# A change to a kernel

A Trainium2 kernel in raw Bass. Each change is traced through the code before it is run; then its result is given, and at the end why.

## The inputs

From the reference program:

~~~python
kernel_name = 'mk_xattn_ffn_d1_seqx_r4_7d4b97'
~~~

The reference program's inputs, by name, type and shape:

~~~text
x: float32 [4, 1024, 256]
ctx_1024: float32 [4, 77, 256]
mask_BxS2_bk0: bool [4, 77]
L0_xattn_Wq: float32 [256, 256]
L0_xattn_bq: float32 [256]
L0_xattn_Wk: float32 [256, 256]
L0_xattn_bk: float32 [256]
L0_xattn_Wv: float32 [256, 256]
L0_xattn_bv: float32 [256]
L0_xattn_Wo: float32 [256, 256]
L0_xattn_bo: float32 [256]
L0_ffn_Wr: float32 [256, 8]
L0_ffn_W1: float32 [8, 256, 1024]
L0_ffn_W2: float32 [8, 1024, 256]
~~~

## The kernel

This version passes the check below. Parts that the changes do not touch are left out, as marked.

~~~python
from contextlib import ExitStack
import numpy as np
import concourse.bass as bass
from concourse import mybir
from concourse.alu_op_type import AluOpType as ALU
F32 = mybir.dt.float32
BF16 = mybir.dt.bfloat16
I32 = mybir.dt.int32
U8 = mybir.dt.uint8
ACT = mybir.ActivationFunctionType
AX = mybir.AxisListType
P = 128
B, S, D = 4, 1024, 256
H = 16
DH = D // H
SK = 77
E, FF = 8, 1024
TOK = B * S
CAP = int(1.25 * TOK / E)
KD = D // P
HH = H // KD
HQ = HH // 2
TPG = 4
GT = TPG * P
NG = TOK // GT
GPB = S // GT
CH = -(-HH * SK // P)
PAD = (CH * P - HH * SK)
FC = FF // P
SC = CAP // P
MIN_TILES = 2
BANK = 512
ROW = D + 4
MEAN, RSTD, GATE, TOKEN = D, D + 1, D + 2, D + 3
EPS = 1e-5
MASKED = -3.0e38
FAR = 65536.0
GPI = 2
def wait(eng, sem, value):
    if isinstance(value, int) and value <= 0:
        return
    eng.wait_ge(sem, value)
class Stage:
    def __init__(self, pair, parity):
        self.pair, self.parity = pair, parity
    def count(self, per, more=0):
        if isinstance(self.pair, int):
            return per * (GPI * self.pair + self.parity) + more
        return self.pair * (GPI * per) + (per * self.parity + more)
    def turns(self, per, more=0):
        return self.pair * per + more
def pipeline(eng, step):
    def at(g):
        return Stage(g // GPI, g % GPI) if 0 <= g < NG else None
    def peeled(g):
        step(at(g + 1), at(g), at(g - 1), at(g - 2))
    for g in range(-1, GPI):
        peeled(g)
    with eng.Fori(1, NG // GPI - 1) as pair:
        for par in range(GPI):
            stages = []
            for lag in (-1, 0, 1, 2):
                q = (par - lag) % GPI
                stages.append(Stage(pair + (par - lag - q) // GPI, q))
            step(*stages)
    for g in range(NG - GPI, NG + 2):
        peeled(g)
def experts(eng, step):
    step(Stage(0, 0), Stage(0, 1))
    step(Stage(0, 1), Stage(1, 0))
    with eng.Fori(1, E // GPI - 1) as pair:
        step(Stage(pair, 0), Stage(pair, 1))
        step(Stage(pair, 1), Stage(pair + 1, 0))
    step(Stage(E // GPI - 1, 0), Stage(E // GPI - 1, 1))
    step(Stage(E // GPI - 1, 1), None)
def windows_of(tiles):
    windows = -(-tiles * P // BANK)
    return tiles * P // windows, windows
def skipped_too(c, tiles):
    return 1 if c < tiles - 1 else SC - tiles + 1
def xattn_moe(nc, x, ctxT, mask, wqT, bq, wkT, bk, wvT, bv, woT, bo, wr, w1, w2, out):
    ctx = ExitStack()
    with ctx:
        def sb(name, shape, dt=F32):
            return ctx.enter_context(nc.sbuf_tensor(name, shape, dt))
        def sem(name):
            return ctx.enter_context(nc.semaphore(name))
        slots_dram = nc.dram_tensor("slot_rows", (E * CAP, ROW), F32, kind="Internal").ap()
        ident = sb("ident", [P, P])
        before = sb("before", [P, P], BF16)
        ones = sb("ones", [P, P], BF16)
        headmask = sb("headmask", [P, HH])
        zeros = sb("zeros", [P, ROW])
        token_no = sb("token_no", [P, TOK // P])
        rank = sb("rank", [P, TPG, E])
        neg_half = sb("neg_half", [P, TPG])
        wq_sb = sb("wq_sb", [P, KD, D])
        wk_sb = sb("wk_sb", [P, KD, D])
        wv_sb = sb("wv_sb", [P, KD, D])
        wo_sb = sb("wo_sb", [P, KD, D])
        wr_sb = sb("wr_sb", [P, KD, P])
        bq_sb = sb("bq_sb", [P, KD])
        bk_sb = sb("bk_sb", [P, KD])
        bv_sb = sb("bv_sb", [P, D])
        bo_sb = sb("bo_sb", [P, D])
        ctx_sb = sb("ctx_sb", [P, KD, B * SK])
        mask_u8 = sb("mask_u8", [1, B * SK], U8)
        mask_row = sb("mask_row", [P, B, HQ * SK], BF16)
        x_sb = sb("x_sb", [P, TOK // P, D])
        kT = sb("kT", [P, KD, B * SK])
        kblk_mem = sb("kblk_mem", [P, B * KD * HH * SK])
        v_nat = sb("v_nat", [SK, B, D])
        vblk_mem = sb("vblk_mem", [P, B * KD * CH * P])
        v_now = sb("v_now", [P, KD * CH, P])
        xn = sb("xn", [P, TPG, D])
        xnT = sb("xnT", [P, KD, GT])
        qT = [sb(f"qT{i}", [P, KD, GT]) for i in range(GPI)]
        probs = [sb(f"probs{i}", [P, H * SK + PAD]) for i in range(2)]
        rowmax = sb("rowmax", [P, 2, H])
        sums = sb("sums", [P, TPG, H])
# ... lines 121 to 128 left out
        base = sb("base", [P, TPG, D])
# ... lines 130 to 155 left out
        kflat = kblk_mem[:, :].rearrange("p (b m c) -> p b m c", b=B, m=KD)
# ... lines 157 to 172 left out
        sc_ps = ctx.enter_context(nc.psum_tensor("sc_ps", [P, 4, 512], F32))
        pt = [ctx.enter_context(nc.psum_tensor(f"pt{i}", [P, 512], F32)) for i in range(2)]
        wk = [ctx.enter_context(nc.psum_tensor(f"wk{i}", [P, 512], F32)) for i in range(2)]
        scores = sc_ps[:, :, 0:HQ * SK].rearrange("p q (h k) -> p q h k", h=HQ)
        kv_loaded = sem("kv_loaded")
# ... lines 178 to 186 left out
        y_sent = [sem(f"y_sent{i}") for i in range(GPI)]
        consts_set = sem("consts_set")
        consts_cut = sem("consts_cut")
        mask_ready = sem("mask_ready")
        kT_ps = sem("kT_ps")
        kT_ready = sem("kT_ready")
        kblk_ready = sem("kblk_ready")
        v_ps = sem("v_ps")
        v_nat_ready = sem("v_nat_ready")
# ... lines 196 to 199 left out
        rstd1_step = sem("rstd1_step")
        rstd1_ready = sem("rstd1_ready")
        xn_ready = sem("xn_ready")
        xb_ready = sem("xb_ready")
        xnT_ps = sem("xnT_ps")
        xnT_ready = sem("xnT_ready")
        q_ps = sem("q_ps")
        q_ready = sem("q_ready")
        scores_ready = sem("scores_ready")
        rowmax_ready = sem("rowmax_ready")
        shifted = sem("shifted")
        probs_ready = sem("probs_ready")
        sums_ready = sem("sums_ready")
        rsum_ready = sem("rsum_ready")
        probsT_ps = sem("probsT_ps")
        probsT_ready = sem("probsT_ready")
        rsum_wide_ready = sem("rsum_wide_ready")
        rsumT_ps = sem("rsumT_ps")
        attn_ps = sem("attn_ps")
# ... lines 219 to 258 left out
        V_PARTS = KD * (HH + sum(1 for h in range(HH) if h * SK // P != ((h + 1) * SK - 1) // P))
        ATTN_W_LOADS = 5
        KV_LOADS = 6
        def group(s, j=0, n=TPG):
            if isinstance(s.pair, int):
                t = TPG * (GPI * s.pair + s.parity) + j
                return slice(t, t + n)
            return bass.ds(s.pair * (GPI * TPG) + (TPG * s.parity + j), n)
        def by_tiles(eng, e, body):
            if isinstance(e.pair, int):
                n = GPI * e.pair + e.parity
                cell = tiles_used[0:1, n:n + 1]
            else:
                cell = tiles_used[0:1, bass.ds(e.pair * GPI + e.parity, 1)]
            used = eng.value_load(cell, min_val=MIN_TILES, max_val=SC)
            for tiles in range(MIN_TILES, SC + 1):
                with eng.If(used == tiles):
                    body(tiles)
        block = ctx.enter_context(nc.Block())
        waits_passed = sem("waits_passed")
        def wait_alone(eng, sem, value):
            wait(eng, sem, value)
            if not isinstance(value, int):
                eng.sem_inc(waits_passed, 1)
        @block.sync
        def _(sp):
            def load_x(s):
                wait(sp, x_loaded[s.parity], s.turns(16))
                sp.dma_start(x_sb[:, group(s), :], x_tiles[:, group(s), :]).then_inc(x_loaded[s.parity], 16)
            sp.sem_inc(base_stored, 16)
# ... lines 289 to 292 left out
            sp.dma_start(wo_sb[:, :, :], woT.rearrange("(k p) n -> p k n", p=P)).then_inc(w_attn_loaded, 16)
            sp.dma_start(bo_sb[:, :], bo.rearrange("(a n) -> a n", a=1).broadcast_to([P, D])).then_inc(w_attn_loaded, 16)
            sp.wait_ge(consts_set, 1)
            sp.dma_start(wr_sb[:, :, 0:E], wr.rearrange("(k p) e -> p k e", p=P)).then_inc(w_attn_loaded, 16)
            with sp.Fori(1, NG // GPI) as pair:
# ... lines 298 to 301 left out
            for h in range(HH):
                r = h * SK
                while r < (h + 1) * SK:
# ... lines 305 to 310 left out
                    r = end
            sp.wait_ge(consts_set, 1)
            sp.dma_start(slots_dram.rearrange("(p s) r -> p s r", p=P),
                         zeros[:, None, :].broadcast_to([P, E * CAP // P, ROW])).then_inc(slots_zeroed, 16)
            def load_weights(e, number):
                sp.dma_start(w1_sb[e.parity], w1[number].rearrange("e (k p) f -> p (e k) f", p=P)).then_inc(w_loaded[e.parity], 16)
                sp.dma_start(w2_sb[e.parity], w2[number].rearrange("e (c p) d -> p (e c) d", p=P)).then_inc(w_loaded[e.parity], 16)
            def step(nxt, cur, prev, old):
                number = GPI * old.pair + old.parity if old and isinstance(old.pair, int) else None
                if number == NG - 3:
                    sp.wait_ge(v_now_ready, B)
                    load_weights(Stage(0, 0), slice(0, 1))
                if number == NG - 2:
                    sp.wait_ge(scores_ready, TOK // P)
                    load_weights(Stage(0, 1), slice(1, 2))
                if number == NG - 1:
                    for par in range(GPI):
                        sp.wait_ge(rows_sent[par], 16 * TOK // P // GPI)
                    for par in range(GPI):
                        load_slots(Stage(0, par))
                if old:
                    wait(sp, base_ready, old.count(1, 2))
                    sp.dma_start(out_tiles[:, group(old), :], base[:, :, :]).then_inc(base_stored, 16)
            def load_slots(e):
                if isinstance(e.pair, int):
                    n = (GPI * e.pair + e.parity) * CAP
                    src = slots_dram[n:n + CAP, :]
                else:
                    src = slots_dram[bass.ds(e.pair * (GPI * CAP) + e.parity * CAP, CAP), :]
                wait(sp, y_ready, e.count(SC, -SC))
                sp.dma_start(srow[e.parity], src.rearrange("(s p) r -> p s r", p=P)).then_inc(srow_loaded[e.parity], 16)
            pipeline(sp, step)
            with sp.Fori(1, E // GPI) as pair:
                for par in range(GPI):
                    e = Stage(pair, par)
                    load_slots(e)
                    wait(sp, y_ps, e.count(SC, -SC))
                    load_weights(e, bass.ds(pair * GPI + par, 1))
            sp.wait_ge(base_stored, 16 * (NG + 1))
        @block.gpsimd
        def _(pool):
            pool.sem_inc(rows_free, GPI)
            pool.sem_inc(scales_ready, 1)
            pool.memset(zeros[:, :], 0.0)
            pool.memset(wr_sb[:, :, :], 0.0).then_inc(consts_set, 1)
            pool.memset(ident[:, :], 1.0)
            pool.memset(before[:, :], 1.0)
            pool.memset(ones[:, :], 1.0)
            pool.memset(headmask[:, :], 1.0)
            pool.memset(taken[:, :], 0.0).then_inc(taken_ready, 1)
            pool.memset(neg_half[:, :], -0.5)
            for q in probs:
                pool.memset(q[:, H * SK:], 0.0)
            pool.memset(mask_row[:, :, :], 0.0).then_inc(consts_set, 1)
            pool.wait_ge(consts_set, 2)
            pool.affine_select(out=ident[:, :], in_=ident[:, :], compare_op=ALU.is_equal, fill=0.0,
                               base=0, pattern=[[-1, P]], channel_multiplier=1)
            pool.affine_select(out=before[:, :], in_=before[:, :], compare_op=ALU.is_gt, fill=0.0,
                               base=0, pattern=[[1, P]], channel_multiplier=-1)
            pool.iota(token_no[:, :], [[P, TOK // P]], base=1, channel_multiplier=1,
                      allow_small_or_imprecise_dtypes=True)
            pool.iota(rank[:, :, :], [[0, TPG], [-1, E]], base=E, channel_multiplier=0,
                      allow_small_or_imprecise_dtypes=True)
            pool.affine_select(out=headmask[:, :], in_=headmask[:, :], compare_op=ALU.is_ge, fill=0.0,
                               base=0, pattern=[[-DH, HH]], channel_multiplier=1).then_inc(consts_cut, 1)
# ... lines 376 to 378 left out
            def inverse_std(s, var, moments, y, yy, result, step, steps, mv):
                def then(k, ins):
                    ins.then_inc(step, 1)
                    (wait_alone if k == 4 else wait)(pool, step, s.count(steps, k))
                wait_alone(pool, moments, s.count(1, 1))
                then(1, pool.tensor_scalar(var[:, :], mv[:, :, 1], EPS, None, ALU.add))
                then(2, pool.tensor_tensor(y[:, :], var[:, :], neg_half[:, :], ALU.pow))
                then(3, pool.tensor_tensor(yy[:, :], y[:, :], y[:, :], ALU.mult))
                then(4, pool.tensor_tensor(yy[:, :], yy[:, :], var[:, :], ALU.mult))
                then(5, pool.tensor_scalar(yy[:, :], yy[:, :], -0.5, 1.5, ALU.mult, ALU.add))
                return pool.tensor_tensor(result, y[:, :], yy[:, :], ALU.mult)
            def rstd_first(s):
                wait(pool, xn_ready, s.count(1))
                inverse_std(s, var1, moments1, y1, yy1, rstd1[:, :], rstd1_step, 5, mv1).then_inc(rstd1_ready, 1)
            def spread_rsum(s):
                wait(pool, rsum_ready, s.count(1, 1))
                wait_alone(pool, rsumT_ps, s.count(KD))
                pool.tensor_copy(rsum_wide[:, :, :].rearrange("p t (h d) -> p t h d", h=H),
                                 rsum[:, :, :, None].broadcast_to([P, TPG, H, DH])).then_inc(rsum_wide_ready, 1)
            def add_output_bias(s):
                wait(pool, xn_ready, s.count(1, 1))
                pool.tensor_tensor(x_sb[:, group(s), :], x_sb[:, group(s), :],
                                   bo_sb[:, None, :].broadcast_to([P, TPG, D]), ALU.add).then_inc(xb_ready, 1)
            def second_rstd(s):
                r = rows[s.parity]
                inverse_std(s, var2, moments2, y2, yy2, rstd2[:, :], rstd2_step, 8, mv2).then_inc(rstd2_step, 1)
                wait_alone(pool, rstd2_step, s.count(8, 6))
                pool.tensor_copy(r[:, :, RSTD], rstd2[:, :]).then_inc(rstd2_step, 1)
                pool.tensor_copy(r[:, :, MEAN], mv2[:, :, 0]).then_inc(rstd2_step, 1)
            def base_scales(s):
                r = rows[s.parity]
                wait_alone(pool, base_ready, s.count(1, 1))
                pool.tensor_scalar(drop[:, :], keep[:, :], 1.0, None, ALU.subtract).then_inc(base_step, 1)
                pool.wait_ge(base_step, s.count(2, 1))
                pool.tensor_tensor(drs[:, :], drop[:, :], r[:, :, RSTD], ALU.mult).then_inc(base_step, 1)
                wait_alone(pool, base_step, s.count(2, 2))
                pool.tensor_scalar(scale_b[:, :], drs[:, :], -1.0, 1.0, ALU.mult, ALU.add)
                pool.tensor_tensor(shift_b[:, :], drs[:, :], r[:, :, MEAN], ALU.mult).then_inc(scales_ready, 1)
            def dispatch(s):
                wait_alone(pool, route_ready, s.count(1, 1))
                for j in range(TPG):
                    pool.indirect_dma_start(slots_dram, bass.IndirectOffsetOnAxis(ap=slot[s.parity][:, j:j + 1], axis=0),
                                            rows[s.parity][:, j, :], None, bounds_check=E * CAP - 1,
                                            oob_is_err=False).then_inc(rows_sent[s.parity], 16)
            def step(nxt, cur, prev, old):
                if prev and old is None:
                    pool.wait_ge(slots_zeroed, 16)
                if prev:
                    spread_rsum(prev)
                if nxt:
                    rstd_first(nxt)
                if cur is None and nxt:
                    for b in range(B):
                        for m in range(KD):
                            if b == 0 and m == 0:
                                pool.wait_ge(kT_ready, KD)
                            pool.tensor_tensor(
                                kblk[:, b, m, :, :],
                                kT[:, m, b * SK:(b + 1) * SK][:, None, :].broadcast_to([P, HH, SK]),
                                headmask[:, :][:, :, None].broadcast_to([P, HH, SK]), ALU.mult).then_inc(kblk_ready, 1)
                    pool.memset(vblk_mem[:, :], 0.0).then_inc(vblk_zeroed, 1)
                    pool.wait_ge(w_attn_loaded, 16 * ATTN_W_LOADS)
                if nxt:
                    add_output_bias(nxt)
                if prev:
                    second_rstd(prev)
                if old:
                    dispatch(old)
                    base_scales(old)
                    wait(pool, rows_sent[old.parity], old.turns(16 * TPG, 16 * TPG))
                    pool.sem_inc(rows_free, 1)
            pipeline(pool, step)
            pool.wait_ge(base_stored, 16 * (NG + 1))
            def send_rows(e, following):
                for c in range(SC):
                    if c == 0:
                        wait(pool, dest_ready, e.count(1, 1))
                    wait_alone(pool, y_ready, e.count(SC, c + 1))
                    pool.indirect_dma_start(out_rows, bass.IndirectOffsetOnAxis(ap=dest[e.parity][:, c:c + 1], axis=0),
                                            y_sb[e.parity][:, c, :], None, bounds_check=TOK - 1,
                                            oob_is_err=False).then_inc(y_sent[e.parity], 16)
            experts(pool, send_rows)
            for par in range(GPI):
                pool.wait_ge(y_sent[par], 16 * SC * E // GPI)
        @block.scalar
        def _(act):
            act.dma_start(ctx_sb[:, :, :], ctxT.rearrange("(k p) n -> p k n", p=P)).then_inc(kv_loaded, 16)
            act.dma_start(wk_sb[:, :, :], wkT.rearrange("(k p) n -> p k n", p=P)).then_inc(kv_loaded, 16)
            act.dma_start(bk_sb[:, :], bk[:, :]).then_inc(kv_loaded, 16)
            act.dma_start(wv_sb[:, :, :], wvT.rearrange("(k p) n -> p k n", p=P)).then_inc(kv_loaded, 16)
            act.dma_start(bv_sb[:, :], bv.rearrange("(a n) -> a n", a=1).broadcast_to([P, D])).then_inc(kv_loaded, 16)
            act.dma_start(mask_u8[:, :], mask.rearrange("(a b) k -> a (b k)", a=1)).then_inc(kv_loaded, 16)
            act.sem_inc(base_ready, 1)
            act.wait_ge(w_attn_loaded, 16 * ATTN_W_LOADS)
            def copy_xnT(s):
                for e in range(KD):
                    wait(act, xnT_ps, s.count(KD, e + 1))
                    act.copy(xnT[:, e, :], wk[e][:, :]).then_inc(xnT_ready, 1)
            def bias_queries(s):
                for m in range(KD):
                    wait(act, q_ps, s.count(KD, m + 1))
                    act.activation(qT[s.parity][:, m, :], wk[m][:, :], ACT.Identity,
                                   bias=bq_sb[:, m:m + 1]).then_inc(q_ready, 1)
            def exponentials(s, j):
                wait(act, shifted, s.count(TPG, j + 1))
                act.activation(probs[j % 2][:, 0:H * SK], probs[j % 2][:, 0:H * SK], ACT.Exp).then_inc(probs_ready, 1)
            def copy_probsT(s, j):
                for r, (c0, n) in enumerate(((0, 4), (4, 4), (8, 2))):
                    wait(act, probsT_ps, s.count(3 * TPG, 3 * j + r + 1))
                    act.copy(probsT[s.parity][:, c0:c0 + n, j * P:(j + 1) * P],
                             pt[r % 2][:, 0:n * P].rearrange("p (c q) -> p c q", c=n)).then_inc(probsT_ready, 1)
            def copy_attn(s, m):
                wait(act, attn_ps, s.count(KD, m + 1))
                wait(act, attnT_ready, s.count(KD, m - 1))
                act.copy(attnU[:, m, :], wk[0][:, :]).then_inc(attnU_ready, 1)
            def place_values(s):
                if isinstance(s.pair, int):
                    src = vblk[:, s.pair, :, :]
                else:
                    src = vblk[:, bass.ds(s.pair, 1), :, :].rearrange("p b c n -> p (b c) n")
                wait(act, v_placed, 16 * V_PARTS)
                wait(act, attn_ps, s.count(KD))
                act.copy(v_now[:, :, :], src).then_inc(v_now_ready, 1)
            def rows_without_expert(s):
                wait(act, scales_ready, s.count(1, 2))
                wait(act, base_stored, s.count(16, 16))
                for j in range(TPG):
                    last = act.activation(base[:, j, :], rows[s.parity][:, j, 0:D], ACT.Identity,
                                          bias=shift_b[:, j:j + 1], scale=scale_b[:, j:j + 1])
                last.then_inc(base_ready, 1)
            def copy_tT(s):
                for k in range(KD):
                    wait(act, tT_ps, s.count(KD, k + 1))
                    act.copy(tT[:, k, :], wk[k][:, :]).then_inc(tT_ready, 1)
            def step(nxt, cur, prev, old):
                if old:
                    copy_tT(old)
                if prev:
                    copy_probsT(prev, TPG - 1)
                if cur:
                    exponentials(cur, 0)
                if prev:
                    copy_attn(prev, 0)
                if old:
                    wait(act, lgT_ps, old.count(1, 1))
                    act.copy(lgT[:, :], wk[1][:, :]).then_inc(lgT_ready, 1)
                if cur:
                    copy_probsT(cur, 0)
                    exponentials(cur, 1)
                if prev:
                    copy_attn(prev, 1)
                if old:
                    wait(act, lsh_ready, old.count(1, 1))
                    act.activation(lexp[:, :, :], lsh[:, :, :], ACT.Exp).then_inc(lexp_ready, 1)
                if cur:
                    copy_probsT(cur, 1)
                    exponentials(cur, 2)
                if nxt:
                    copy_xnT(nxt)
                if cur:
                    copy_probsT(cur, 2)
                    exponentials(cur, 3)
                if nxt:
                    bias_queries(nxt)
                if cur and cur.parity == 0:
                    place_values(cur)
                if old:
                    rows_without_expert(old)
            pipeline(act, step)
            def copy_tT_slots(e):
                wait(act, tT_slots_ps, e.count(3, 1))
                act.copy(tT_slots[:, 0, 0:4 * P], pt[0][:, :]).then_inc(tT_slots_ready, 1)
                wait(act, tT_slots_ps, e.count(3, 2))
                act.copy(tT_slots[:, 1, 0:4 * P], pt[1][:, :]).then_inc(tT_slots_ready, 1)
                wait(act, tT_slots_ps, e.count(3, 3))
                act.copy(tT_slots[:, :, 4 * P:5 * P],
                         pt[0][:, 0:KD * P].rearrange("p (k s) -> p k s", k=KD)).then_inc(tT_slots_ready, 1)
            copy_tT_slots(Stage(0, 0))
            act.wait_ge(tiles_ready, 1)
            def rectify_hidden(e, following):
                def rectify(tiles):
                    n, windows = windows_of(tiles)
                    for f in range(0, FC, 3 - windows):
                        part = windows * f
                        wait(act, hidden_ps, e.count(2 * FC, 2 // windows * (part + 1)))
                        act.activation(hidden[:, f, 0:n], sc_ps[:, part % 4, 0:n],
                                       ACT.Relu).then_inc(hidden_ready[0], 3 - windows)
                by_tiles(act, e, rectify)
                if following:
                    copy_tT_slots(following)
            experts(act, rectify_hidden)
        @block.vector
        def _(dve):
            dve.wait_ge(kv_loaded, 16 * KV_LOADS)
            dve.wait_ge(consts_set, 2)
            dve.tensor_scalar(mask_row[0:1, :, :].rearrange("p b (h k) -> p b h k", h=HQ),
                              mask_u8[:, :].rearrange("p (b k) -> p b k", b=B)[:, :, None, :].broadcast_to([1, B, HQ, SK]),
                              MASKED, None, ALU.mult).then_inc(mask_ready, 1)
            for m in range(KD):
                dve.wait_ge(kT_ps, m + 1)
                dve.tensor_scalar(kT[:, m, :], wk[m][:, 0:B * SK], bk_sb[:, m:m + 1], float(DH) ** -0.5,
                                  ALU.add, ALU.mult).then_inc(kT_ready, 1)
            for i in range(B // 2):
                dve.wait_ge(v_ps, i + 1)
                dve.tensor_tensor(v_nat[:, 2 * i:2 * i + 2, :], pt[i][0:SK, :].rearrange("p (b n) -> p b n", b=2),
                                  bv_sb[0:SK, None, :].broadcast_to([SK, 2, D]), ALU.add).then_inc(v_nat_ready, 1)
            def first_moments(s):
                wait(dve, x_loaded[s.parity], s.turns(16, 16))
                wait(dve, moments1, s.count(1))
                for j in range(TPG):
                    last = dve.bn_stats(bn1[:, j, :], x_sb[:, group(s, j, 1), :].rearrange("p a d -> p (a d)"))
                last.then_inc(bn1_done, 1)
                wait_alone(dve, bn1_done, s.count(1, 1))
                for j in range(TPG):
                    last = dve.bn_aggr(mv1[:, j, :], bn1[:, j, :])
                last.then_inc(moments1, 1)
            def first_norm(s):
                wait(dve, rstd1_ready, s.count(1, 1))
                wait(dve, xnT_ps, s.count(KD))
                for j in range(TPG):
                    last = dve.tensor_scalar(xn[:, j:j + 1, :], x_sb[:, group(s, j, 1), :], mv1[:, j, 0:1], rstd1[:, j:j + 1],
                                             ALU.subtract, ALU.mult)
                last.then_inc(xn_ready, 1)
            def shift_scores(s, j):
                m = rowmax[:, j % 2, :]
                wait(dve, scores_ready, s.count(TPG, j + 1))
                dve.tensor_reduce(m, scores, AX.X, ALU.max).then_inc(rowmax_ready, 1)
                wait(dve, rowmax_ready, s.count(TPG, j + 1))
                wait(dve, probsT_ps, s.count(3 * TPG, 3 * (j - 1)))
                dve.tensor_tensor(probs[j % 2][:, 0:H * SK].rearrange("p (q h k) -> p q h k", q=4, h=HQ), scores,
                                  m.rearrange("p (q h) -> p q h", q=4)[:, :, :, None].broadcast_to([P, 4, HQ, SK]),
                                  ALU.subtract).then_inc(shifted, 1)
            def sum_probs(s, j):
                wait(dve, probs_ready, s.count(TPG, j + 1))
                if j == 0:
                    wait(dve, rsum_ready, s.count(1))
                dve.tensor_reduce(sums[:, j, :], probs[j % 2][:, 0:H * SK].rearrange("p (h k) -> p h k", h=H),
                                  AX.X, ALU.add).then_inc(sums_ready, 1)
            def invert_sums(s):
                wait(dve, sums_ready, s.count(TPG, TPG))
                wait(dve, rsum_wide_ready, s.count(1))
                dve.reciprocal(rsum[:, :, :], sums[:, :, :]).then_inc(rsum_ready, 1)
            def normalise_attn(s, m):
                wait(dve, attnU_ready, s.count(KD, m + 1))
                wait(dve, rsumT_ps, s.count(KD, m + 1))
                wait(dve, proj_ps, s.count(2))
                dve.tensor_tensor(attnT[:, m, :], attnU[:, m, :], pt[1 - m][:, :], ALU.mult).then_inc(attnT_ready, 1)
            def add_residual(s):
                r = rows[s.parity]
                wait(dve, xb_ready, s.count(1, 1))
                wait(dve, rows_free, s.count(1, 1))
                wait(dve, base_ready, s.count(1))
                for h in range(2):
                    wait(dve, proj_ps, s.count(2, h + 1))
                    dve.tensor_tensor(r[:, 2 * h:2 * h + 2, 0:D], wk[h][:, :].rearrange("p (t d) -> p t d", t=2),
                                      x_sb[:, group(s, 2 * h, 2), :], ALU.add).then_inc(x1_ready, 1)
            def second_moments(s):
                r = rows[s.parity]
                wait(dve, x1_ready, s.count(2, 2))
                wait(dve, t_ready, s.count(1))
                for j in range(TPG):
                    last = dve.bn_stats(bn2[:, j, :], r[:, j, 0:D])
                last.then_inc(bn2_done, 1)
                wait_alone(dve, bn2_done, s.count(1, 1))
                for j in range(TPG):
                    last = dve.bn_aggr(mv2[:, j, :], bn2[:, j, :])
                last.then_inc(moments2, 1)
            def second_norm(s):
                r = rows[s.parity]
                wait(dve, rstd2_step, s.count(8, 8))
                wait(dve, tT_ps, s.count(KD))
                for j in range(TPG):
                    last = dve.tensor_scalar(t_sb[:, j, :], r[:, j, 0:D], r[:, j, MEAN:MEAN + 1], r[:, j, RSTD:RSTD + 1],
                                             ALU.subtract, ALU.mult)
                last.then_inc(t_ready, 1)
            def choose(s):
                def then(k, ins):
                    ins.then_inc(choice_step, 1)
                    dve.wait_ge(choice_step, s.count(3, k))
# ... lines 658 to 667 left out
            def place(s):
                def then(k, ins):
                    ins.then_inc(place_step, 1)
                    dve.wait_ge(place_step, s.count(3, k))
                r = rows[s.parity]
                wait(dve, prefix_ps, s.count(1, 1))
                dve.tensor_tensor(posm[:, :, :], wk[1][:, 0:TPG * E].rearrange("p (t e) -> p t e", t=TPG),
                                  onehot[:, :, :], ALU.mult).then_inc(posm_ready, 1)
                dve.tensor_reduce(group_taken[:, :], onehot[:, :, :].rearrange("p t e -> p e t"), AX.X, ALU.add)
                wait(dve, lexp_ready, s.count(1, 1))
                dve.tensor_reduce(esum[:, :], lexp[:, :, :], AX.X, ALU.add)
                wait(dve, scales_ready, s.count(1, 1))
                then(1, dve.tensor_scalar(first[:, :], cmax[:, :], float(-CAP), float(E * CAP), ALU.mult, ALU.add))
                dve.tensor_tensor(taken[:, :], taken[:, :], group_taken[:, :], ALU.add).then_inc(taken_ready, 1)
                dve.reciprocal(pmax[:, :], esum[:, :])
                then(2, dve.tensor_reduce(pos[:, :], posm[:, :, :], AX.X, ALU.add))
                dve.tensor_scalar(keep[:, :], pos[:, :], float(CAP), None, ALU.is_lt)
                dve.tensor_scalar(past[:, :], pos[:, :], float(CAP), FAR, ALU.is_ge, ALU.mult)
                then(3, dve.tensor_tensor(slotf[:, :], first[:, :], pos[:, :], ALU.add))
                dve.tensor_tensor(slot[s.parity][:, :], slotf[:, :], past[:, :], ALU.add)
                dve.tensor_tensor(r[:, :, GATE], pmax[:, :], keep[:, :], ALU.mult)
                dve.tensor_copy(r[:, :, TOKEN], token_no[:, group(s)]).then_inc(route_ready, 1)
            def step(nxt, cur, prev, old):
                if cur:
                    shift_scores(cur, 0)
                if prev:
                    sum_probs(prev, TPG - 1)
                    invert_sums(prev)
                if nxt:
                    first_moments(nxt)
                if cur:
                    shift_scores(cur, 1)
                    sum_probs(cur, 0)
                if prev:
                    normalise_attn(prev, 0)
                if old:
                    choose(old)
                if prev:
                    normalise_attn(prev, 1)
                if nxt:
                    first_norm(nxt)
                if cur:
                    shift_scores(cur, 2)
                    sum_probs(cur, 1)
                if old:
                    place(old)
                if prev:
                    add_residual(prev)
                    second_moments(prev)
                if cur:
                    shift_scores(cur, 3)
                    sum_probs(cur, 2)
                if prev:
                    second_norm(prev)
            pipeline(dve, step)
            def normalise_slots(e):
                r = srow[e.parity]
                wait(dve, srow_loaded[e.parity], e.turns(16, 16))
                wait(dve, tT_slots_ps, e.count(3))
                for c in range(SC):
                    last = dve.tensor_scalar(t_slots[:, c, :], r[:, c, 0:D], r[:, c, MEAN:MEAN + 1], r[:, c, RSTD:RSTD + 1],
                                             ALU.subtract, ALU.mult)
                last.then_inc(t_slots_ready, 1)
                wait(dve, y_sent[e.parity], e.turns(16 * SC))
                wait(dve, dest_ready, e.count(1))
                dve.tensor_scalar(empty[:, :], r[:, :, TOKEN], 0.0, FAR, ALU.is_equal, ALU.mult).then_inc(empty_ready, 1)
                dve.wait_ge(empty_ready, e.count(1, 1))
                dve.scalar_tensor_tensor(dest[e.parity][:, :], r[:, :, TOKEN], -1.0, empty[:, :],
                                         ALU.add, ALU.add).then_inc(dest_ready, 1)
            dve.wait_ge(totals_ps, 1)
            tiles_before = None
            for i, full in enumerate(range(MIN_TILES, SC)):
# ... lines 740 to 742 left out
                else:
                    dve.wait_ge(tiles_step, i)
                    last = dve.scalar_tensor_tensor(result[:, :], wk[0][:, 0:E], float(full * P), tiles_before[:, :],
                                                    ALU.is_gt, ALU.add)
                last.then_inc(tiles_ready if full == SC - 1 else tiles_step, 1)
                tiles_before = result
            dve.wait_ge(tiles_ready, 1)
            normalise_slots(Stage(0, 0))
            def expert_step(e, following):
                def rectify_and_weigh(tiles):
                    n, windows = windows_of(tiles)
                    for f in range(2 - windows, FC, 3 - windows):
# ... lines 755 to 758 left out
                        dve.tensor_scalar(hidden[:, f, (windows - 1) * n:windows * n], sc_ps[:, part % 4, 0:n],
                                          0.0, None, ALU.max).then_inc(hidden_ready[1], 3 - windows)
                    for c in range(tiles):
                        wait(dve, y_ps, e.count(SC, c + 1))
                        dve.scalar_tensor_tensor(y_sb[e.parity][:, c, :], wk[(SC * e.parity + c) % 2][:, 0:D],
                                                 srow[e.parity][:, c, GATE:GATE + 1], srow[e.parity][:, c, 0:D],
                                                 ALU.mult, ALU.add).then_inc(y_ready, skipped_too(c, tiles))
                by_tiles(dve, e, rectify_and_weigh)
            experts(dve, expert_step)
        @block.tensor
        def _(pe):
            pe.wait_ge(kv_loaded, 16 * KV_LOADS)
            for m in range(KD):
                for k in range(KD):
# ... lines 773 to 776 left out
                for k in range(KD):
                    last = pe.matmul(pt[b // 2][0:SK, (b % 2) * D:(b % 2 + 1) * D], ctx_sb[:, k, b * SK:(b + 1) * SK],
                                     wv_sb[:, k, :], start=(k == 0), stop=(k == KD - 1))
                if b % 2:
                    last.then_inc(v_ps, 1)
            pe.wait_ge(consts_cut, 2)
            pe.wait_ge(kT_ready, KD)
            pe.wait_ge(v_nat_ready, B // 2)
            pe.wait_ge(w_attn_loaded, 16 * ATTN_W_LOADS)
            pe.wait_ge(mask_ready, 1)
            def transpose_xn(s):
                wait(pe, xn_ready, s.count(1, 1))
                wait(pe, x1_ready, s.count(2, -2))
                wait(pe, q_ready, s.count(KD))
                for k in range(KD):
                    for j in range(TPG):
                        last = pe.transpose(wk[k][:, j * P:(j + 1) * P], xn[:, j, k * P:(k + 1) * P], ident[:, :])
                    last.then_inc(xnT_ps, 1)
            def queries(s):
                wait(pe, xnT_ready, s.count(KD, KD))
                for m in range(KD):
                    for k in range(KD):
                        last = pe.matmul(wk[m][:, :], wq_sb[:, k, m * P:(m + 1) * P], xnT[:, k, :],
                                         start=(k == 0), stop=(k == KD - 1))
                    last.then_inc(q_ps, 1)
            def score(s, j):
                if j == 0:
                    wait(pe, q_ready, s.count(KD, KD))
                if isinstance(s.pair, int):
                    mrow, krow = mask_row[:, s.pair, :], kflat[:, s.pair, :, :]
                else:
                    mrow = mask_row[:, bass.ds(s.pair, 1), :].rearrange("p b c -> p (b c)")
                    krow = kflat[:, bass.ds(s.pair, 1), :, :].rearrange("p b m c -> p (b m) c")
                wait(pe, shifted, s.count(TPG, j))
                for q in range(4):
                    m, c = q // 2, (q % 2) * HQ * SK
                    pe.matmul(sc_ps[:, q, 0:HQ * SK], ones[:, :], mrow, start=True, stop=False)
                    last = pe.matmul(sc_ps[:, q, 0:HQ * SK], qT[s.parity][:, m, j * P:(j + 1) * P],
                                     krow[:, m, c:c + HQ * SK], start=False, stop=True)
                last.then_inc(scores_ready, 1)
            def transpose_probs(s, j):
                wait(pe, probs_ready, s.count(TPG, j + 1))
                if j == 1:
                    wait(pe, attnT_ready, s.count(KD))
                for r, (c0, n) in enumerate(((0, 4), (4, 4), (8, 2))):
                    wait(pe, probsT_ready, s.count(3 * TPG, 3 * j + (1 if r == 2 else 0)))
                    for i in range(n):
                        m, c = (c0 + i) // CH, (c0 + i) % CH
                        at = m * HH * SK + c * P
                        last = pe.transpose(pt[r % 2][:, i * P:(i + 1) * P], probs[j % 2][:, at:at + P], ident[:, :])
                    last.then_inc(probsT_ps, 1)
            def transpose_rsum(s, running):
                wait(pe, rsum_wide_ready, s.count(1, 1))
                wait(pe, probsT_ready, s.count(3 * TPG, 3 * TPG + (3 if running else 0)))
                for m in range(KD):
                    for j in range(TPG):
                        last = pe.transpose(pt[1 - m][:, j * P:(j + 1) * P], rsum_wide[:, j, m * P:(m + 1) * P], ident[:, :])
                    last.then_inc(rsumT_ps, 1)
            def weigh_values(s, m):
                if m == 0:
                    wait(pe, probsT_ready, s.count(3 * TPG, 3 * TPG))
                    wait(pe, v_now_ready, s.turns(1, 1))
                    wait(pe, tT_ready, s.count(KD))
                else:
                    wait(pe, attnU_ready, s.count(KD, 1))
                for c in range(CH):
                    last = pe.matmul(wk[0][:, :], v_now[:, m * CH + c, :], probsT[s.parity][:, m * CH + c, :],
                                     start=(c == 0), stop=(c == CH - 1))
                last.then_inc(attn_ps, 1)
            def project(s):
                wait(pe, attnT_ready, s.count(KD, KD))
                for h in range(2):
                    if h == 1:
                        wait(pe, posm_ready, s.count(1))
                    for j in range(2):
                        for m in range(KD):
                            last = pe.matmul(wk[h][:, j * D:(j + 1) * D], attnT[:, m, (2 * h + j) * P:(2 * h + j + 1) * P],
                                             wo_sb[:, m, :], start=(m == 0), stop=(m == KD - 1))
                    last.then_inc(proj_ps, 1)
            def transpose_t(s, ahead):
                wait(pe, t_ready, s.count(1, 1))
                wait(pe, q_ready, s.count(KD, KD + ahead * KD))
                for k in range(KD):
                    for j in range(TPG):
                        last = pe.transpose(wk[k][:, j * P:(j + 1) * P], t_sb[:, j, k * P:(k + 1) * P], ident[:, :])
                    last.then_inc(tT_ps, 1)
            def router_logits(s):
                wait(pe, tT_ready, s.count(KD, KD))
                for k in range(KD):
                    last = pe.matmul(wk[1][:, :], wr_sb[:, k, :], tT[:, k, :], start=(k == 0), stop=(k == KD - 1))
                last.then_inc(lgT_ps, 1)
            def transpose_logits(s):
                wait(pe, lgT_ready, s.count(1, 1))
                for j in range(TPG):
                    last = pe.transpose(wk[1][:, j * P:(j + 1) * P], lgT[:, j * P:(j + 1) * P], ident[:, :])
                last.then_inc(logits_ps, 1)
            def count_before(s):
                wait(pe, onehot_ready, s.count(1, 1))
                wait(pe, taken_ready, s.count(1, 1))
                dst = wk[1][:, 0:TPG * E]
                pe.matmul(dst, before[:, :], onehot[:, :, :], start=True, stop=False)
                for j in range(TPG):
                    pe.matmul(wk[1][:, j * E:(j + 1) * E], ones[:, :], taken[:, :], start=False, stop=False)
                for j in range(1, TPG):
                    for i in range(j):
                        last = pe.matmul(wk[1][:, j * E:(j + 1) * E], ones[:, :], onehot[:, i, :], start=False,
                                         stop=(j == TPG - 1 and i == j - 1))
                last.then_inc(prefix_ps, 1)
            def step(nxt, cur, prev, old):
                if cur:
                    if cur.parity == 0:
                        wait(pe, kblk_ready, cur.turns(KD, KD))
                    score(cur, 0)
                if old:
                    transpose_t(old, 2 if cur else 1 if prev else 0)
                if prev:
                    transpose_probs(prev, TPG - 1)
                    weigh_values(prev, 0)
                if old:
                    router_logits(old)
                if cur:
                    score(cur, 1)
                    transpose_probs(cur, 0)
                if old:
                    transpose_logits(old)
                if prev:
                    transpose_rsum(prev, cur is not None)
                    weigh_values(prev, 1)
                if cur:
                    score(cur, 2)
                if old:
                    count_before(old)
                if cur:
                    transpose_probs(cur, 1)
                if prev:
                    project(prev)
                if cur:
                    score(cur, 3)
                if nxt:
                    transpose_xn(nxt)
                if cur:
                    transpose_probs(cur, 2)
                if nxt:
                    queries(nxt)
            pipeline(pe, step)
            def transpose_slots(e):
# ... lines 923 to 931 left out
                last.then_inc(tT_slots_ps, 1)
            pe.wait_ge(taken_ready, NG + 1)
            pe.wait_ge(x1_ready, 2 * NG)
            pe.matmul(wk[0][:, 0:E], ones[:, :], taken[:, :], start=True, stop=True).then_inc(totals_ps, 1)
            transpose_slots(Stage(0, 0))
            pe.wait_ge(tiles_ready, 1)
            def expert_step(e, following):
                def products(tiles):
# ... lines 940 to 953 left out
                    for c in range(tiles):
# ... lines 955 to 958 left out
                        last.then_inc(y_ps, skipped_too(c, tiles))
                wait(pe, w_loaded[e.parity], e.turns(32, 32))
                wait(pe, tT_slots_ready, e.count(3, 3))
                by_tiles(pe, e, products)
            experts(pe, expert_step)
def kernel(x, ctx_1024, mask_BxS2_bk0, L0_xattn_Wq, L0_xattn_bq, L0_xattn_Wk, L0_xattn_bk, L0_xattn_Wv, L0_xattn_bv,
# ... lines 965 to 979 left out
    args = [nc.dram_tensor(name, a.shape, mybir.dt.from_np(a.dtype), kind="ExternalInput").ap() for name, a in arrays.items()]
    args.append(nc.dram_tensor("out_x", (B, S, D), F32, kind="ExternalOutput").ap())
# ... lines 982 to 985 left out
~~~

## The check

Each version is built for the chip and then run in the instruction-level simulator with its race detector on. The run must end, and the outputs must be finite and agree with the reference within bounds. A version can fail by a data race, a semaphore race, a deadlock, NaN or inf, wrong values, a read of memory that it has not written, or a refusal by the build. The simulator fills memory that was never written with NaN and refuses most reads of bytes that still belong to an earlier tile.

## Change 1, to the kernel above

~~~diff
--- before.py
+++ after.py
@@ -104,8 +104,8 @@
         bv_sb = sb("bv_sb", [P, D])
         bo_sb = sb("bo_sb", [P, D])
         ctx_sb = sb("ctx_sb", [P, KD, B * SK])
-        mask_u8 = sb("mask_u8", [1, B * SK], U8)
-        mask_row = sb("mask_row", [P, B, HQ * SK], BF16)
+        mask_u8 = sb("mask_u8", [P, B * SK], U8)
+        mask_add = sb("mask_add", [P, B, SK])
         x_sb = sb("x_sb", [P, TOK // P, D])
         kT = sb("kT", [P, KD, B * SK])
         kblk_mem = sb("kblk_mem", [P, B * KD * HH * SK])
@@ -206,6 +206,7 @@
         q_ps = sem("q_ps")
         q_ready = sem("q_ready")
         scores_ready = sem("scores_ready")
+        masked = sem("masked")
         rowmax_ready = sem("rowmax_ready")
         shifted = sem("shifted")
         probs_ready = sem("probs_ready")
@@ -358,10 +359,9 @@
             pool.memset(ones[:, :], 1.0)
             pool.memset(headmask[:, :], 1.0)
             pool.memset(taken[:, :], 0.0).then_inc(taken_ready, 1)
-            pool.memset(neg_half[:, :], -0.5)
             for q in probs:
                 pool.memset(q[:, H * SK:], 0.0)
-            pool.memset(mask_row[:, :, :], 0.0).then_inc(consts_set, 1)
+            pool.memset(neg_half[:, :], -0.5).then_inc(consts_set, 1)
             pool.wait_ge(consts_set, 2)
             pool.affine_select(out=ident[:, :], in_=ident[:, :], compare_op=ALU.is_equal, fill=0.0,
                                base=0, pattern=[[-1, P]], channel_multiplier=1)
@@ -440,11 +440,12 @@
                     pool.wait_ge(w_attn_loaded, 16 * ATTN_W_LOADS)
                 if nxt:
                     add_output_bias(nxt)
-                if prev:
-                    second_rstd(prev)
                 if old:
                     dispatch(old)
                     base_scales(old)
+                if prev:
+                    second_rstd(prev)
+                if old:
                     wait(pool, rows_sent[old.parity], old.turns(16 * TPG, 16 * TPG))
                     pool.sem_inc(rows_free, 1)
             pipeline(pool, step)
@@ -467,7 +468,7 @@
             act.dma_start(bk_sb[:, :], bk[:, :]).then_inc(kv_loaded, 16)
             act.dma_start(wv_sb[:, :, :], wvT.rearrange("(k p) n -> p k n", p=P)).then_inc(kv_loaded, 16)
             act.dma_start(bv_sb[:, :], bv.rearrange("(a n) -> a n", a=1).broadcast_to([P, D])).then_inc(kv_loaded, 16)
-            act.dma_start(mask_u8[:, :], mask.rearrange("(a b) k -> a (b k)", a=1)).then_inc(kv_loaded, 16)
+            act.dma_start(mask_u8[:, :], mask.rearrange("(a b) k -> a (b k)", a=1).broadcast_to([P, B * SK])).then_inc(kv_loaded, 16)
             act.sem_inc(base_ready, 1)
             act.wait_ge(w_attn_loaded, 16 * ATTN_W_LOADS)
             def copy_xnT(s):
@@ -511,10 +512,10 @@
                     wait(act, tT_ps, s.count(KD, k + 1))
                     act.copy(tT[:, k, :], wk[k][:, :]).then_inc(tT_ready, 1)
             def step(nxt, cur, prev, old):
+                if prev:
+                    copy_probsT(prev, TPG - 1)
                 if old:
                     copy_tT(old)
-                if prev:
-                    copy_probsT(prev, TPG - 1)
                 if cur:
                     exponentials(cur, 0)
                 if prev:
@@ -542,7 +543,9 @@
                     bias_queries(nxt)
                 if cur and cur.parity == 0:
                     place_values(cur)
-                if old:
+                if nxt is None and cur is None and prev is None:
+                    rows_without_expert(Stage(NG // GPI - 1, 0))
+                if old and (cur or prev is None):
                     rows_without_expert(old)
             pipeline(act, step)
             def copy_tT_slots(e):
@@ -570,9 +573,7 @@
         @block.vector
         def _(dve):
             dve.wait_ge(kv_loaded, 16 * KV_LOADS)
-            dve.wait_ge(consts_set, 2)
-            dve.tensor_scalar(mask_row[0:1, :, :].rearrange("p b (h k) -> p b h k", h=HQ),
-                              mask_u8[:, :].rearrange("p (b k) -> p b k", b=B)[:, :, None, :].broadcast_to([1, B, HQ, SK]),
+            dve.tensor_scalar(mask_add[:, :, :], mask_u8[:, :].rearrange("p (b k) -> p b k", b=B),
                               MASKED, None, ALU.mult).then_inc(mask_ready, 1)
             for m in range(KD):
                 dve.wait_ge(kT_ps, m + 1)
@@ -582,6 +583,7 @@
                 dve.wait_ge(v_ps, i + 1)
                 dve.tensor_tensor(v_nat[:, 2 * i:2 * i + 2, :], pt[i][0:SK, :].rearrange("p (b n) -> p b n", b=2),
                                   bv_sb[0:SK, None, :].broadcast_to([SK, 2, D]), ALU.add).then_inc(v_nat_ready, 1)
+            dve.wait_ge(mask_ready, 1)
             def first_moments(s):
                 wait(dve, x_loaded[s.parity], s.turns(16, 16))
                 wait(dve, moments1, s.count(1))
@@ -601,12 +603,19 @@
                 last.then_inc(xn_ready, 1)
             def shift_scores(s, j):
                 m = rowmax[:, j % 2, :]
+                row = probs[j % 2][:, 0:H * SK].rearrange("p (q h k) -> p q h k", q=4, h=HQ)
+                if isinstance(s.pair, int):
+                    add = mask_add[:, s.pair, :]
+                else:
+                    add = mask_add[:, bass.ds(s.pair, 1), :].rearrange("p b k -> p (b k)")
                 wait(dve, scores_ready, s.count(TPG, j + 1))
-                dve.tensor_reduce(m, scores, AX.X, ALU.max).then_inc(rowmax_ready, 1)
+                wait(dve, probsT_ps, s.count(3 * TPG, 3 * (j - 1)))
+                wait(dve, sums_ready, s.count(TPG, j - 1))
+                dve.tensor_tensor(row, scores, add[:, None, None, :].broadcast_to([P, 4, HQ, SK]), ALU.add).then_inc(masked, 1)
+                wait(dve, masked, s.count(TPG, j + 1))
+                dve.tensor_reduce(m, row, AX.X, ALU.max).then_inc(rowmax_ready, 1)
                 wait(dve, rowmax_ready, s.count(TPG, j + 1))
-                wait(dve, probsT_ps, s.count(3 * TPG, 3 * (j - 1)))
-                dve.tensor_tensor(probs[j % 2][:, 0:H * SK].rearrange("p (q h k) -> p q h k", q=4, h=HQ), scores,
-                                  m.rearrange("p (q h) -> p q h", q=4)[:, :, :, None].broadcast_to([P, 4, HQ, SK]),
+                dve.tensor_tensor(row, row, m.rearrange("p (q h) -> p q h", q=4)[:, :, :, None].broadcast_to([P, 4, HQ, SK]),
                                   ALU.subtract).then_inc(shifted, 1)
             def sum_probs(s, j):
                 wait(dve, probs_ready, s.count(TPG, j + 1))
@@ -708,9 +717,10 @@
                     first_norm(nxt)
                 if cur:
                     shift_scores(cur, 2)
+                if old:
+                    place(old)
+                if cur:
                     sum_probs(cur, 1)
-                if old:
-                    place(old)
                 if prev:
                     add_residual(prev)
                     second_moments(prev)
@@ -783,7 +793,6 @@
             pe.wait_ge(kT_ready, KD)
             pe.wait_ge(v_nat_ready, B // 2)
             pe.wait_ge(w_attn_loaded, 16 * ATTN_W_LOADS)
-            pe.wait_ge(mask_ready, 1)
             def transpose_xn(s):
                 wait(pe, xn_ready, s.count(1, 1))
                 wait(pe, x1_ready, s.count(2, -2))
@@ -803,16 +812,14 @@
                 if j == 0:
                     wait(pe, q_ready, s.count(KD, KD))
                 if isinstance(s.pair, int):
-                    mrow, krow = mask_row[:, s.pair, :], kflat[:, s.pair, :, :]
+                    krow = kflat[:, s.pair, :, :]
                 else:
-                    mrow = mask_row[:, bass.ds(s.pair, 1), :].rearrange("p b c -> p (b c)")
                     krow = kflat[:, bass.ds(s.pair, 1), :, :].rearrange("p b m c -> p (b m) c")
-                wait(pe, shifted, s.count(TPG, j))
+                wait(pe, masked, s.count(TPG, j))
                 for q in range(4):
                     m, c = q // 2, (q % 2) * HQ * SK
-                    pe.matmul(sc_ps[:, q, 0:HQ * SK], ones[:, :], mrow, start=True, stop=False)
                     last = pe.matmul(sc_ps[:, q, 0:HQ * SK], qT[s.parity][:, m, j * P:(j + 1) * P],
-                                     krow[:, m, c:c + HQ * SK], start=False, stop=True)
+                                     krow[:, m, c:c + HQ * SK], start=True, stop=True)
                 last.then_inc(scores_ready, 1)
             def transpose_probs(s, j):
                 wait(pe, probs_ready, s.count(TPG, j + 1))
@@ -883,14 +890,15 @@
                                          stop=(j == TPG - 1 and i == j - 1))
                 last.then_inc(prefix_ps, 1)
             def step(nxt, cur, prev, old):
-                if cur:
-                    if cur.parity == 0:
-                        wait(pe, kblk_ready, cur.turns(KD, KD))
+                if cur and cur.parity == 0:
+                    wait(pe, kblk_ready, cur.turns(KD, KD))
+                if prev:
+                    transpose_probs(prev, TPG - 1)
+                if old:
+                    transpose_t(old, 2 if cur else 1 if prev else 0)
+                if cur:
                     score(cur, 0)
-                if old:
-                    transpose_t(old, 2 if cur else 1 if prev else 0)
-                if prev:
-                    transpose_probs(prev, TPG - 1)
+                if prev:
                     weigh_values(prev, 0)
                 if old:
                     router_logits(old)
~~~

### Trace

1. The hunks in order.
- Buffers: `mask_u8` becomes [P, 308]; `mask_row` is replaced by fp32 `mask_add` [P, B, SK]; new semaphore `masked`.
- Pool constants: the `mask_row` memset goes; `neg_half` carries the second `consts_set` increment.
- Pool step: `dispatch(old)`, `base_scales(old)` move ahead of `second_rstd(prev)`.
- ACT: the mask DMA broadcasts to 128 partitions; `copy_probsT(prev, 3)` moves ahead of `copy_tT(old)`; `rows_without_expert` of group 6 is deferred to the last step.
- DVE: `mask_add` is built without the `consts_set` wait; a `mask_ready` wait is added; `shift_scores` becomes add, max, subtract on `probs[j % 2]`; `place(old)` moves ahead of `sum_probs(cur, 1)`.
- PE: the `mask_ready` wait and the mask matmul go; `score` waits on `masked`; the step begins `transpose_probs(prev, 3)`, `transpose_t(old)`, `score(cur, 0)`.

2. Mask values. `mask_add` is written whole by DVE after `kv_loaded >= 96`, and `dve.wait_ge(mask_ready, 1)` precedes its first read. `s.pair` is the batch, since GPB = 2 = GPI. Score plus -3e38 stays finite in fp32, and minus the row max it stays finite, so Exp gives 0. The add has one PSUM input. The single matmul has `start=True` and 4·77 = 308 columns in one bank. The removed `consts_set` wait guarded only `mask_row`; the count still reaches 2 for Pool's own wait.

3. `masked` counts. Tile n = 4g + j makes `masked` equal n + 1. PE waits for `masked >= n` before overwriting `sc_ps`; the add of tile n-1 is now the only reader of `scores`, so that is the right wait. The write into `probs[j % 2]` waits `probsT_ps >= 12g + 3(j-1)` (transposes of tile n-2 done) and `sums_ready >= 4g + j - 1` (sum of tile n-2 done). For j = 0 that is `sum_probs(prev, 2)`, issued in the previous step; for j = 2 it is `sum_probs(cur, 0)`, issued before. The max and the subtract are each behind a same-engine wait. `rowmax[:, j % 2]` is reread only by tile n-2's subtract, which precedes Exp n-2 and hence `sums_ready`.

4. Pool reorder. Step g has cur = g, prev = g-1, old = g-2. `dispatch(old)` waits for `route_ready` from `place(old)`, which waits for `scales_ready >= g-1`, from the previous step. `second_rstd(prev)` needs `moments2`, which DVE produces after `place(old)` and `add_residual(prev)`. That one waits for `rows_free >= g`, given at the end of Pool's step g-1. `dispatch(old)` reads MEAN and RSTD written by `second_rstd` a step earlier; DVE's `second_norm` waited on `rstd2_step` before `place`, so `route_ready` orders them.

5. PE and ACT reorder. `transpose_probs(prev, 3)` at r = 2 needs ACT's first copy, which now leads ACT's step, ahead of `copy_tT`. `transpose_t(old)` needs `t_ready` and `q_ready` from the previous step. `weigh_values(prev, 0)` still waits for `tT_ready` before writing `wk[0]`. DVE's `sum_probs(cur, 1)` needs Exp 1 only, and `place(old)` needs `prefix_ps`, which PE gives after `score(cur, 2)`, itself needing `masked` of tile 1. No cycle appears in the steady steps.

6. The tail on ACT. `pipeline` peels g = 6, 7, 8, 9. Step 7: cur = 7, old = 5, so `rows_without_expert(5)` runs. Step 8: cur None, prev = 7, old = 6; the first condition fails on `prev is None`, and `old and (cur or prev is None)` is false, so nothing runs. Step 9: all three None, so group 6 (`Stage(3, 0)`) then group 7 run at the end of the step. `base_ready` starts at 1 and reaches g + 2 after group g: 7 after group 5, 8 after group 6, 9 after group 7.

7. Who waits for `base_ready >= 8`? `add_residual(7)` waits `count(1)` = 7, already met. SP waits for 8 before storing group 6. Pool's `base_scales(7)` waits `count(1, 1)` = 8, in step 9 after `dispatch(7)`. Does ACT reach group 6's rows in step 9 without needing either? It first does `copy_tT(7)`, the `lgT` copy and the `lexp` Exp. These need `t_ready` 8 (DVE step 8, after Pool's `second_rstd(7)`), `lgT_ps` and `lsh_ready` from `choose(7)`. Pool's step 8 runs `dispatch(6)`, `base_scales(6)` (needs `base_ready >= 7`), then `second_rstd(7)`. The waits inside `choose` are partly left out. In the printed lines none of these depends on SP's store of group 6.

8. `rows_without_expert(6)` waits `scales_ready >= 8` (after `base_scales(6)`) and `base_stored >= 112` (initial 16 plus stores 0 to 5). Both are met. `scale_b` and `shift_b` still hold group 6, because `base_scales(7)` waits for this very instruction's increment. Group 7 then waits `scales_ready >= 9` and `base_stored >= 128`, which needs SP's store of group 6.

9. SP's order. Step 8 (number = 6): waits `scores_ready >= 32`, loads weights for expert 1, waits `base_ready >= 8`, stores group 6. Step 9 (number = 7): waits `rows_sent`, 256 per parity, given by `dispatch(6)` and `dispatch(7)`, which precede `base_scales(7)`; then `load_slots` for both parities; then waits for `base_ready >= 9`. `y_ready` waits there are -5 and 0, so skipped. The chain completes.

10. Does deferring the read of `rows[0]` or the write of `base` meet a reuse of memory? The definitions of `rows`, `srow`, `w1_sb`, `w2_sb`, `t_slots` and `y_sb` are left out. The waits `v_now_ready >= B` and `scores_ready >= 32` before `load_weights` match the last readers of `vblk_mem` and `kblk_mem`. `place_values(6)` is unchanged, and `scores_ready >= 32` still marks the last score matmul. On SP, `load_slots` follows the wait for `base_ready >= 8`, so the deferred read of `rows[0]` precedes `srow` loads, and DVE's `normalise_slots` follows those. No group 8 rewrites `rows[0]`.

11. Semaphore exactness in the tail. `base_ready` 8 and 9: the ninth increment waits on `scales_ready >= 9`, which follows Pool's wait for 8, and on `base_stored >= 128`, which follows SP's. `place(7)` waits `scales_ready >= 8` before overwriting `keep`, which `base_scales(6)` read ahead of that increment. `rows_sent` per parity: Pool waits for 64 more at each step's end before the next same-parity dispatch.

12. PSUM banks under the new PE order. `transpose_probs(prev, 3)` writes `pt[0]`, `pt[1]` after `probsT_ready >= 12(g-1) + 9`. The DVE readers of `pt` in `normalise_attn(g-2)` finished before `project(g-2)` waited on `attnT_ready`. `transpose_t` writes `wk` after `q_ready`; at step 9 (ahead 0) `t_ready` 8 follows `add_residual(7)`'s reads through `x1_ready`. The removed `shifted` wait on PE also implied earlier DVE work; `masked` of tile n-1 is one instruction pair earlier within the same `shift_scores`, behind the same predecessors. With `score(cur, 0)` now after `transpose_t`, that write has lost the implied `shifted` wait, but `t_ready` of group g-2 already follows `add_residual(g-2)`.

13. Weighing. No deadlock, unordered access or wrong value follows from the printed lines. The riskiest new accesses are the add into `probs[j % 2]`, closed by `wait(dve, sums_ready, s.count(TPG, j - 1))` and the `probsT_ps` wait, and the deferred `rows_without_expert(6)`, closed by Pool's `base_ready` wait. What remains open is aliasing in the omitted buffers and register use for the new dynamic slice on DVE. The forecast is a pass.

Verdict before the run: it passes the check (chance of passing: 77 in 100).

### Result

The version passed the check.

## Why change 1 passed

A near version failed with a data race:

~~~text
RaceCondition: Single-core race (core 0)
READ(ident) without proper synchronization with prior op WRITE(ident) which is Pool instruction #7, but this READ is only synchronized with Pool instructions through #6.
Prior Instruction I-227 :  PL Memset out=[dt.float32@ident_set:[[128, 128], [1, 128]]] mode=Const constant=1065353216 
Current Instruction I-237 :  PL TensorScalarAffineSelect wait:S[consts_set]>=2 out=[dt.float32@ident_set:[[128, 128], [1, 128]]] in=[R[Pool_zero], dt.float32@ident_set:[[128, 128], [1, 128]]] base=0 pattern=[[-1, 128]] channel_multiplier=1 compare_op=AluOpType.is_equal fill_value=nan 
~~~

From that version to this one:

~~~diff
--- before.py
+++ after.py
@@ -360,8 +360,7 @@
             pool.memset(headmask[:, :], 1.0)
             pool.memset(taken[:, :], 0.0).then_inc(taken_ready, 1)
-            pool.memset(neg_half[:, :], -0.5)
             for q in probs:
                 pool.memset(q[:, H * SK:], 0.0)
-            pool.sem_inc(consts_set, 1)
+            pool.memset(neg_half[:, :], -0.5).then_inc(consts_set, 1)
             pool.wait_ge(consts_set, 2)
             pool.affine_select(out=ident[:, :], in_=ident[:, :], compare_op=ALU.is_equal, fill=0.0,
@@ -612,4 +611,5 @@
                 wait(dve, scores_ready, s.count(TPG, j + 1))
                 wait(dve, probsT_ps, s.count(3 * TPG, 3 * (j - 1)))
+                wait(dve, sums_ready, s.count(TPG, j - 1))
                 dve.tensor_tensor(row, scores, add[:, None, None, :].broadcast_to([P, 4, HQ, SK]), ALU.add).then_inc(masked, 1)
                 wait(dve, masked, s.count(TPG, j + 1))
~~~

The easiest place to break was the Pool constants. The change deletes the `mask_row` memset, which carried the second `consts_set` increment, and `pool.wait_ge(consts_set, 2)` is what orders the memsets of `ident`, `before` and `headmask` before the `affine_select` calls that read them. The passing version moves that increment onto the last memset: `pool.memset(neg_half[:, :], -0.5).then_inc(consts_set, 1)`. In the original kernel the `mask_row` memset, also last, gave the same protection.

The near version used `pool.sem_inc(consts_set, 1)`. The count still reached 2, but the only `consts_set` increment tied to a write was the one on `wr_sb`, the memset just before `ident`. The message shows this: I-237 waits on `consts_set >= 2` and is synchronized through Pool instruction #6, while I-227, the memset of `ident`, is #7.

The rule comes from the Trainium skill, PSUM — Partial Sum Buffer: an increment attached to an engine instruction fires on its completion, while a sequencer instruction waits only until earlier work is dispatched. That page states it for a nop after a matmul, so its use for a Pool `sem_inc` is likely, and the message agrees. The near version on a chip: not run. The simulator pass does not settle the chip.

The trace in hindsight. The forecast was right. Step 2 passed over the place where the near version broke: "the count still reaches 2 for Pool's own wait" is true, but the near version also reached 2 and raced. What holds is that a memset after `ident` carries the increment, which step 1 noted and no step tested. Step 13 ranked other accesses as riskiest. Steps 3 and 6 to 9 carried the forecast, and their counts recompute. Steps 7 and 10 rested on left-out lines: the waits in `choose` and the buffer definitions. The pass settles both doubts of step 13, aliasing and register use, for the build and the simulator.

To carry over. When a change deletes the instruction that carried a `then_inc`, check which instruction carries the increment afterwards and whether it follows every write the wait guards. A matching count from a bare `sem_inc` does not show that those writes have completed.
